# A change to a kernel

A Trainium2 kernel in raw Bass. Each change is traced through the code before it is run; then its result is given, and at the end why.

## The inputs

From the reference program:

~~~python
kernel_name = 'mk_prb_d2_jaxref_r8_631ba5'
~~~

The reference program's inputs, by name, type and shape:

~~~text
L0_attn_x: float32 [2, 1024, 128]
L0_attn_Wq: float32 [128, 128]
L0_attn_bq: float32 [128]
L0_attn_Wk: float32 [128, 128]
L0_attn_bk: float32 [128]
L0_attn_Wv: float32 [128, 128]
L0_attn_bv: float32 [128]
L0_attn_Wo: float32 [128, 128]
L0_attn_bo: float32 [128]
L0_ffn_Wr: float32 [8, 128]
L0_ffn_W1: float32 [8, 128, 512]
L0_ffn_b1: float32 [8, 512]
L0_ffn_W2: float32 [8, 512, 128]
L0_ffn_b2: float32 [8, 128]
L1_attn_Wq: float32 [1024, 128]
L1_attn_Wk: float32 [256, 128]
L1_attn_Wv: float32 [256, 128]
L1_attn_Wo: float32 [128, 1024]
L1_ffn_W_in: float32 [2040, 128]
L1_ffn_b_in: float32 [2040]
L1_ffn_W_out: float32 [128, 2040]
~~~

## The kernel

This version passes the check below. Parts that the changes do not touch are left out, as marked.

~~~python
import math
from contextlib import ExitStack
import numpy as np
import concourse.bass as bass
from concourse import mybir
ALU = mybir.AluOpType
ACT = mybir.ActivationFunctionType
AX = mybir.AxisListType
F32 = mybir.dt.float32
BF16 = mybir.dt.bfloat16
P = 128
B, S, D = 2, 1024, 128
NT = B * S // P
TB = S // P
CH = 512
# ... lines 16 to 19 left out
SHIFT0 = 64
NSH = 3
# ... lines 22 to 26 left out
VW1 = DH1 + 1
# ... lines 28 to 34 left out
class Chain:
    def __init__(self, eng, sem, start=0):
        self.eng, self.sem, self.start, self.n = eng, sem, start, 0
    def __call__(self, ins):
        ins.then_inc(self.sem, 1)
        self.n += 1
        self.eng.wait_ge(self.sem, self.start + self.n)
def is_at(n, value):
    return isinstance(n, int) and n == value
def wait(eng, sem, value):
    if not (isinstance(value, int) and value <= 0):
        eng.wait_ge(sem, value)
# ... lines 47 to 49 left out
    def sb(self, name, shape, dt=F32):
        return self.ctx.enter_context(self.nc.sbuf_tensor(f"{self.stage}_{name}", shape, dt))
    def ps(self, name, shape, dt=F32):
        return self.ctx.enter_context(self.nc.psum_tensor(f"{self.stage}_{name}", shape, dt))
    def sem(self, name):
        return self.ctx.enter_context(self.nc.semaphore(f"{self.stage}_{name}"))
def norm_rows(dve, chain, src, dst, stats, mv, rs, t1, var_ready, root_ready):
    for t in range(NT):
        last = dve.bn_stats(stats[:, t, :], src[:, t, :])
    chain(last)
    for t in range(NT):
        last = dve.bn_aggr(mv[:, t, :], stats[:, t, :])
# ... lines 62 to 73 left out
def project_layer0(nc, g):
    with ExitStack() as ctx:
# ... lines 76 to 91 left out
        ps_t = r.ps("ps_t", [P, 2, CH])
# ... lines 93 to 101 left out
        v_ready, v_kept, r_ready = r.sem("v_ready"), r.sem("v_kept"), r.sem("r_ready")
# ... lines 103 to 105 left out
        with nc.Block() as block:
            @block.sync
            def _(sp):
# ... lines 109 to 119 left out
                for w, order in enumerate(((0, 1, 0, 1, 2, 0), (0, 0, 1, 1, 0, 2))):
                    for b in range(B):
                        for s, part in enumerate(order):
                            sp.dma_start(g.d_stack0[w, b, :, s * DH0:(s + 1) * DH0, :],
                                         parts[:, w, part, b * S:(b + 1) * S]).then_inc(saved, 16)
                sp.wait_ge(saved, 16 * 2 * B * 6)
            @block.vector
            def _(dve):
                dve.memset(g.ones[:, :], 1.0).then_inc(ones_ready, 1)
# ... lines 129 to 145 left out
                for t in range(NT):
                    dve.wait_ge(v_ready, t + 1)
# ... lines 148 to 152 left out
            def _(act):
                act.wait_ge(var_ready, 1)
                act.activation(rs[:, 1, :], rs[:, 0, :], ACT.Sqrt).then_inc(root_ready, 1)
                for c in range(NCQ):
                    act.wait_ge(turned, c + 1)
                    act.activation(g.xnT[:, c * CH:(c + 1) * CH], ps_t[:, c % 2, :], ACT.Copy).then_inc(xnT_ready, 1)
# ... lines 159 to 173 left out
            def _(pe):
                pe.wait_ge(w_in, 16 * 12)
                for t in range(NT):
# ... lines 177 to 179 left out
                    last = pe.transpose(ps_t[:, (t // 4) % 2, (t % 4) * P:(t % 4 + 1) * P], xn[:, t, :], g.ident[:, :])
                    if t % 4 == 3:
                        last.then_inc(turned, 1)
# ... lines 183 to 190 left out
                for t in range(NT):
# ... lines 192 to 195 left out
                    pe.matmul(ps_v[:, t % 2, 0:P], g.ones[0:1, :], bv[0:1, :], start=False, stop=True).then_inc(v_ready, 1)
                for t in range(NT):
                    last = pe.matmul(ps_r[:, t, :], g.xnT[:, t * P:(t + 1) * P], wr[:, :], start=True, stop=True)
                last.then_inc(r_ready, 1)
def attend_layer0(nc, g):
    with ExitStack() as ctx:
        r = Room(nc, ctx, "a0")
        NQ = 4
        GR = 4
        GW = P // GR
        q = r.sb("q", [P, NQ, S], BF16)
# ... lines 207 to 212 stand in the diff
        shift = r.sb("shift", [P, 2, TB, NSH], BF16)
        PW = sum(S - j * P for j in range(TB))
        PO = [sum(S - a * P for a in range(j)) for j in range(TB)]
        prob = r.sb("prob", [P, 2, PW])
        oT = r.sb("oT", [P, S])
        osum = r.sb("osum", [P, TB, VW0])
        rec = r.sb("rec", [P, TB])
        ps_row = r.ps("ps_row", [P, 2, CH])
        ps_col = r.ps("ps_col", [P, 2, S])
        ps_out = r.ps("ps_out", [P, S])
        qk_in = [r.sem(f"qk_in{i}") for i in range(NQ)]
        blank, v_ready = r.sem("blank"), r.sem("v_ready")
        row_ready, row_read = r.sem("row_ready"), r.sem("row_read")
        shift_ready, step = r.sem("shift_ready"), r.sem("step")
# ... lines 227 to 232 stand in the diff
        NU = len(UNITS)
        CU = TB + 1
        STEPS = 4
        assert NU % 2 == 0 and CU % 2 == 1 and NH % NQ == 0
        def row_base(n):
            if is_at(n, 0):
                return NU
            if is_at(n, NH):
                return row_base(NH - 1) + 2
# ... lines 242 to 250 left out
        with nc.Block() as block:
            @block.sync
            def _(sp):
# ... lines 254 to 257 left out
                sp.wait_ge(blank, 2)
                for h in range(NQ):
                    load(h, h)
                with sp.Fori(1, NH // NQ) as i:
                    for h in range(NQ):
                        sp.wait_ge(col_ready, i * (NQ * CU) + (h - NQ + 1) * CU)
                        load(i * NQ + h, h)
            @block.gpsimd
            def _(pool):
                def values(n, p, first=False):
                    if not first:
# ... lines 269 to 280 stand in the diff
                    i, c = UNITS[u]
                    width = min(CH, (i + 1) * P - c * CH)
# ... lines 283 to 291 stand in the diff
                    last.then_inc(row_ready, 1)
                def pv(n, p, x):
                    bank = 0 if x == 1 else 1
                    if x == 0:
                        pe.wait_ge(v_ready, n + 1)
                        wait(pe, out_read, n)
                        pe.wait_ge(col_read, n * CU + (GR + 1))
                    if x == 2:
                        pe.wait_ge(col_read, n * CU + CU)
# ... lines 301 to 304 left out
                    for a in range(GR):
                        j = a if x < 2 else a + GR
                        lo, hi = max(j * P, bank * CH), (bank + 1) * CH
# ... lines 308 to 312 left out
                def section(n, i4, h):
                    p = h % 2
                    rows = not (is_at(n, NH - 1) or is_at(n, NH))
                    ahead = iter(range(NU if rows else 0))
                    def rows_ahead(count):
                        for u in [u for _, u in zip(range(count), ahead)]:
                            nh = (h + 1) % NQ
                            row_unit(n + 1, i4 + (h + 1) // NQ, nh, row_base(n) + u, u)
                    if not is_at(n, NH):
                        wait(pe, col_read, n * CU - 1)
# ... lines 323 to 326 left out
                        m.then_inc(col_ready, 1)
                    rows_ahead(2)
                    for j in range(TB):
                        if not is_at(n, NH):
                            wait(pe, col_read, n * CU + j)
                            if j == 0:
                                pe.wait_ge(col_read, n * CU + 1)
                            buf = (p + j + 1) % 2
                            n_q = S - j * P
                            for c in range(0, n_q, CH):
                                w = min(CH, n_q - c)
                                m = pe.matmul(ps_col[:, buf, c:c + w], k[:, h, j * P:(j + 1) * P],
                                              q[:, h, j * P + c:j * P + c + w], start=True, stop=True)
                                if c == 0:
# ... lines 341 to 347 stand in the diff
                    if not is_at(n, 0):
                        pe.wait_ge(out_read, n)
                        base = row_base(n) + (NU if rows else 0)
                        for x in range(2):
                            pe.wait_ge(row_read, base + (x - 1))
                            for i in range(4):
                                m = pe.transpose(ps_row[:, x, i * P:(i + 1) * P],
                                                 oT[:, (4 * x + i) * P:(4 * x + i + 1) * P], g.ident[:, :])
                            m.then_inc(row_ready, 1)
                pe.wait_ge(blank, 4)
# ... lines 358 to 361 left out
            def _(act):
                def section(n, i4, h):
                    p = h % 2
                    if not is_at(n, NH):
                        act.wait_ge(col_ready, n * CU + 1)
                        act.activation(q[SHIFT0:SHIFT0 + NSH, h, :], ps_col[0:NSH, p, :], ACT.Copy).then_inc(col_read, 1)
                    for j in range(TB):
                        if not is_at(n, NH):
                            act.wait_ge(col_ready, n * CU + (j + 2))
                            if j == 0:
                                wait(act, pv_done, n - 1)
                            act.activation(prob[:, p, PO[j]:PO[j] + S - j * P], ps_col[:, (p + j + 1) % 2, 0:S - j * P],
                                           ACT.Exp, scale=SCALE).then_inc(col_read, 1)
                        if j == 5 and not is_at(n, 0):
                            act.wait_ge(pv_done, n)
                            if not is_at(n, 1):
                                act.wait_ge(row_ready, row_base(n - 1) + (2 if is_at(n, NH) else NU + 2))
# ... lines 379 to 381 left out
            def _(dve):
                def peaks(n, p, base):
                    chain = Chain(dve, step, n * STEPS)
                    for u, (i, c) in enumerate(UNITS):
                        width = min(CH, (i + 1) * P - c * CH)
# ... lines 387 to 391 left out
                    wait(dve, col_ready, n * CU - (2 * CU - 1))
# ... lines 393 to 398 left out
                def keep(n, base):
                    wait(dve, kept, n)
                    for x in range(2):
                        dve.wait_ge(row_ready, base + (x + 1))
                        grouped = ps_row[:, x, :].rearrange("p (i a w) -> p i w a", a=GR, w=GW)[:, :, 0:VW0, :]
                        dve.tensor_reduce(osum[:, 4 * x:4 * x + 4, :], grouped, AX.X, ALU.add).then_inc(row_read, 1)
# ... lines 405 to 412 left out
                def section(n, i4, h):
                    rows = not (is_at(n, NH - 1) or is_at(n, NH))
# ... lines 415 to 418 left out
                set_up = Chain(dve, blank)
                dve.memset(q[:, :, :], 0.0)
                dve.memset(top[:, :, :], -3.0e38)
# ... lines 422 to 427 stand in the diff
def run_experts(nc, g):
    with ExitStack() as ctx:
        r = Room(nc, ctx, "ex")
# ... lines 431 to 444 left out
        with nc.Block() as block:
            @block.sync
            def _(sp):
# ... lines 448 to 453 left out
            def _(pe):
                pe.wait_ge(w_in, 48)
                def second(c, e, first):
# ... lines 457 to 479 left out
            def _(act):
                act.wait_ge(exp_in, 1)
                act.activation(pr[:, :, :], ta[:, :, :], ACT.Exp).then_inc(exp_out, 1)
# ... lines 483 to 496 left out
            def _(dve):
# ... lines 498 to 535 left out
def project_layer1(nc, g):
    with ExitStack() as ctx:
# ... lines 538 to 560 left out
        NQB = AHEAD + 2
        short = r.sb("short", [P, NQB, CH], BF16)
        keys = r.sb("keys", [P, B, KV1, TB, 2 * DH1 + 1], BF16)
        second = r.sb("second", [P, B, KV1, TB, P], BF16)
        kmean = r.sb("kmean", [P, B, KV1, TB], BF16)
        first = r.sb("first", [P, B, H1 // 2, TB, H1], BF16)
# ... lines 567 to 581 left out
        v_ready, v_kept = r.sem("v_ready"), r.sem("v_kept")
        q_ready, rot_a, rot_b, full_ready = r.sem("q_ready"), r.sem("rot_a"), r.sem("rot_b"), r.sem("full_ready")
        k_turned, k_kept, blank = r.sem("k_turned"), r.sem("k_kept"), r.sem("blank")
# ... lines 585 to 598 left out
        NU = len(UNITS)
# ... lines 600 to 602 left out
        with nc.Block() as block:
            @block.sync
            def _(sp):
# ... lines 606 to 624 left out
            def _(pe):
                pe.wait_ge(w_in, 16 * 10)
                def turn(t):
                    if t >= 2:
                        pe.wait_ge(oT_ready, 2 * (t - 1))
                    pe.transpose(ps_a[:, t % 2, 0:P], g.o0[:, t // TB, t % TB, :], g.ident[:, :])
                    pe.transpose(ps_a[0:NE, t % 2, P:2 * P], g.comb[:, t, :], g.ident[:, :]).then_inc(turned, 1)
# ... lines 632 to 688 left out
                def gather(u):
# ... lines 690 to 695 left out
                    for a in range(4):
                        last = pe.matmul(ps_b[0:H1, 1, a * P:(a + 1) * P], first[:, b, m, half * 4 + a, :],
# ... lines 698 to 735 left out
            def _(dve):
# ... lines 737 to 779 left out
                last = Chain(dve, done)
# ... lines 781 to 794 left out
            def _(pool):
                def add(v):
# ... lines 797 to 809 left out
                def place_means(b, n):
                    means = kmean[:, b, n, :].rearrange("p (m i h) -> p m i h", m=1, h=1).broadcast_to([P, 2, TB, H1])
                    mine = own[:, 2 * n:2 * n + 2, :].rearrange("p m (i h) -> p m i h", i=1).broadcast_to([P, 2, TB, H1])
                    pool.tensor_tensor(first[:, b, 2 * n:2 * n + 2, :, :], means, mine, ALU.mult).then_inc(first_ready, 1)
# ... lines 814 to 823 left out
            def _(act):
# ... lines 825 to 852 left out
                def shorten(u):
# ... lines 854 to 856 left out
                    act.activation(short[:, u % NQB, :], full[:, (NK + u) % NBUF, :], ACT.Copy).then_inc(short_ready, 1)
# ... lines 858 to 863 left out
                act.wait_ge(blank, 1)
# ... lines 865 to 878 left out
def attend_layer1(nc, g):
    with ExitStack() as ctx:
        r = Room(nc, ctx, "a1")
        NH = B * H1
# ... lines 883 to 886 left out
        NSC = 4
        AIM = AIM1
        STEADY = 16.0
# ... lines 890 to 906 stand in the diff
        below = r.sb("below", [P, PW])
        spare = r.sb("spare", [P, S])
        trash = r.sb("trash", [P, 2, S], BF16)
        kT = r.sb("kT", [P, 2, CH])
        v = r.sb("v", [P, 2, TB, VW1])
        oT = r.sb("oT", [P, S])
        wo = r.sb("wo", [VW1, H1, P + 1])
        short = r.sb("short", [P, PW], BF16)
        maskq = r.sb("maskq", [P, P], BF16)
        minus = r.sb("minus", [P, P], BF16)
# ... lines 917 to 942 left out
        verdict = r.sb("verdict", [P, TB + 1])
        flag = r.sb("flag", [1, TB + 1], mybir.dt.int32)
        again = r.sb("again", [P, ROUNDS, 8])
        thr = r.sb("thr", [P, TB])
        cutoff = r.sb("cutoff", [P, 2, TB])
        rec = r.sb("rec", [P, TB])
# ... lines 949 to 955 stand in the diff
        table_in, blank = r.sem("table_in"), r.sem("blank")
        s_ready, s_kept, step = r.sem("s_ready"), r.sem("s_kept"), r.sem("step")
        seeded, tallied, moved = r.sem("seeded"), r.sem("tallied"), r.sem("moved")
        found_ready, kinds, marked = r.sem("found_ready"), r.sem("kinds"), r.sem("marked")
        verdict_ready, flag_back, redo = r.sem("verdict_ready"), r.sem("flag_back"), r.sem("redo")
        cutoff_ready, gated = r.sem("cutoff_ready"), r.sem("gated")
        t_ready, t_read, pv_done = r.sem("t_ready"), r.sem("t_read"), r.sem("pv_done")
        oT_ready, proj_ready, x_kept, out_done = r.sem("oT_ready"), r.sem("proj_ready"), r.sem("x_kept"), r.sem("out_done")
        tick = r.sem("tick")
        def parts_of(n):
            if not isinstance(n, int):
                return True, True, True, True, True
            return n + 1 < NH, 0 <= n < NH, 1 <= n <= NH, 2 <= n <= NH + 1, 3 <= n <= NH + 2
# ... lines 969 to 976 left out
        def columns(h, i):
            return sc[:, h % NSC, OFF[i]:OFF[i] + (i + 1) * P]
# ... lines 979 to 981 left out
        with nc.Block() as block:
            @block.sync
            def _(sp):
# ... lines 985 to 1004 left out
                with sp.Fori(1, NH // 2 - 1) as i:
                    for p in range(2):
                        sp.wait_ge(s_ready, (i * 2 + p + 1) * TB)
                        load(i * 2 + 2 + p, p)
                        sp.wait_ge(pv_done, (i * 2 + p - 1) * TU)
                        load_v(i * 2 + p, p)
                for p in range(2):
                    sp.wait_ge(pv_done, (NH - 3 + p) * TU)
# ... lines 1013 to 1019 left out
            def _(pe):
                def scores(n, i2, p, j):
                    i = TILE[j]
                    if j == 0:
                        pe.wait_ge(qk_in[p], i2 * 32 + 32)
                    wait(pe, s_kept, n * TB + (j - 1))
                    width = (i + 1) * P
                    for c in range(0, width, CH):
                        w = min(CH, width - c)
                        pe.matmul(ps_s[:, j % 2, c:c + w], q[:, p, i * P:width], k[:, p, c:c + w],
                                  start=True, stop=True)
# ... lines 1031 to 1058 stand in the diff
                    if t == 0:
                        pe.wait_ge(oT_ready, n * 2 + 2)
                    if t == 6:
                        pe.wait_ge(x_kept, n * TB + 3)
                    weights = wo.rearrange("p h w -> p (h w)")[:, bass.ds((n % H1) * (P + 1), P + 1)]
# ... lines 1064 to 1077 stand in the diff
                    if ahead:
                        scores(n + 1, i2, p1, 2)
                    if leaving:
                        for t in range(6):
                            project(n - 3, t)
                    if ahead:
                        scores(n + 1, i2, p1, 3)
# ... lines 1085 to 1102 stand in the diff
            @block.gpsimd
            def _(pool):
                def seed(n, p):
                    pool.tensor_copy(search[:, p, 0:3, :], g.search.rearrange("p n k i -> p n (k i)")[
                        :, bass.ds(n, 1), 0:3 * TB].rearrange("p n (k i) -> p (n k) i", i=TB)).then_inc(seeded, 1)
                def section(n, i4, h):
                    ahead, _, sorting, _, _ = parts_of(n)
                    if sorting:
                        pool.sem_clear(tick)
                        wait(pool, marked, (n - 1) * EARLY)
# ... lines 1113 to 1115 left out
                        for j in range(EARLY):
# ... lines 1117 to 1121 left out
                            pool.wait_ge(kinds, (n - 1) * EARLY + (j + 1))
                            pool.tensor_tensor(lows(i), columns(h - 1, i), lows(i), ALU.mult).then_inc(marked, 1)
# ... lines 1124 to 1127 left out
            def _(act):
                def count(n, h, c, s):
# ... lines 1130 to 1137 left out
                    u = c * TB + s
                    wait(act, tallied, n * NTAL + (u - 1))
                    act.activation(trash[:, u % 2, 0:(i + 1) * P], columns(h, i), ACT.Sign,
# ... lines 1141 to 1158 stand in the diff
                    for x in range(2):
# ... lines 1160 to 1190 stand in the diff
            def _(dve):
                def section(n, i4, h):
                    ahead, counting, sorting, gating, leaving = parts_of(n)
                    p, p1 = h % 2, (h + 1) % 2
# ... lines 1195 to 1197 left out
                    def did(ins):
                        ins.then_inc(step, 1)
                        made[0] += 1
                        return made[0]
# ... lines 1202 to 1221 left out
                    def mark(i):
                        lane[i] = did(dve.scalar_tensor_tensor(lows(i), columns(hs, i), found[:, i:i + 1], columns(hs, i),
                                                               ALU.is_le, ALU.mult))
                    def sort(i, stage):
                        buf = lows(i)
                        if stage == 0 and i >= TB - EARLY:
                            dve.wait_ge(marked, (n - 1) * EARLY + (TB - i))
                            here()
                        else:
                            after(lane[i])
                        if stage == 0:
                            m = dve.max(sorted_[:, i, 0:8], buf)
                        elif stage == 1:
                            m = dve.match_replace(buf, sorted_[:, i, 0:8], buf, -3.0e38)
                        else:
                            m = dve.max(sorted_[:, i, 8:16], buf)
                        lane[i] = did(m)
                    def keep_scores(j):
                        i = TILE[j]
                        if j == 0:
                            wait(dve, t_ready, (n - 2) * TU)
                        wait(dve, s_kept, (n + 1) * TB + j)
                        dve.wait_ge(s_ready, (n + 1) * TB + (j + 1))
                        shift = g.search.rearrange("p n k i -> p n (k i)")[:, bass.ds(n + 1, 1), 3 * TB + i:3 * TB + i + 1]
                        dve.tensor_scalar(columns(h + 1, i), ps_s[:, j % 2, 0:(i + 1) * P],
                                          shift.rearrange("p n i -> p (n i)"), None, ALU.subtract, ALU.max,
# ... lines 1248 to 1254 stand in the diff
                        chain = Chain(dve, redo)
                        src = columns(hg, i)
                        chain(dve.max(again[:, 0, :], src))
# ... lines 1258 to 1263 left out
                        chain(dve.tensor_scalar(columns(hg, i), columns(hg, i), top, None, ALU.subtract))
                    def judge(number):
                        after(number)
# ... lines 1267 to 1273 stand in the diff
                                with dve.If(is_bad > 0):
                                    do_again(i)
                    def cut_off():
                        dve.scalar_tensor_tensor(cutoff[:, p, :], thr[:, :], STEEP, ceiling[:, :],
                                                 ALU.mult, ALU.min).then_inc(cutoff_ready, 1)
                    def shares(x):
                        lo, hi = ((0, 3), (3, 6), (6, 8))[x]
                        dve.wait_ge(proj_ready, (n - 3) * TB + hi)
                        here()
                        after(did(dve.reciprocal(rec[:, lo:hi], projected[PROJ[lo][0]][:, 0:hi - lo, P])))
                    def leave(x):
                        lo, hi = ((0, 3), (3, 6), (6, 8))[x]
                        out = g.x.rearrange("p (b t) d -> p b (t d)", b=B)
                        for t in range(lo, hi):
                            bank, a = PROJ[t]
                            xs = out[:, bass.ds((n - 3) // H1, 1), t * P:(t + 1) * P].rearrange("p b d -> p (b d)")
                            dve.scalar_tensor_tensor(xs, projected[bank][:, a, 0:P], rec[:, t:t + 1], xs, ALU.mult,
                                                     ALU.add).then_inc(x_kept, 1)
# ... lines 1292 to 1295 left out
                    if is_at(n, -1):
# ... lines 1297 to 1299 left out
                        dve.sem_inc(blank, 3)
                        dve.wait_ge(table_in, 16 * 7)
                        after(did(dve.tensor_scalar(wide_aim[:, :], wide[:, :], AIM, None, ALU.add)))
                    def first_move():
# ... lines 1304 to 1313 left out
                        dve.scalar_tensor_tensor(trials[:, p, 1, :], fac[:, :], -4.0 * AIM, base[:, p, :],
                                                 ALU.mult, ALU.add).then_inc(moved, 1)
# ... lines 1316 to 1319 left out
                    def second_move():
# ... lines 1321 to 1341 left out
                        number = did(dve.tensor_tensor(fac[:, :], fac[:, :], num[:, :], ALU.mult))
                        yield
                        after(number)
                        dve.scalar_tensor_tensor(trials[:, p, 2, :], fac[:, :], 8.0 * STEADY, trials[:, p, 1, :],
                                                 ALU.mult, ALU.add).then_inc(moved, 1)
                    first = first_move() if counting else iter(())
                    second = second_move() if counting else iter(())
# ... lines 1349 to 1444 stand in the diff
                        did(dve.tensor_scalar(bad[:, 0, :], peak[:, hs % NSC, :], FAR, None, ALU.is_ge))
                        after(made[0])
                        number = did(dve.tensor_reduce(thr[:, :], picked[:, :, :], AX.X, ALU.add))
                        did(dve.scalar_tensor_tensor(bad[:, 1, :], peak[:, hs % NSC, :], -FAR, bad[:, 0, :],
                                                     ALU.is_le, ALU.add))
                        after(made[0])
                        after(did(dve.scalar_tensor_tensor(bad[:, 2, :], thr[:, :], 0.0, hits[:, :],
                                                           ALU.is_le, ALU.subtract)))
                        after(did(dve.tensor_tensor(bad[:, 3, :], bad[:, 2, :], limit[:, :], ALU.min)))
                        after(did(dve.tensor_tensor(verdict[:, 0:TB], bad[:, 3, :], bad[:, 1, :], ALU.add)))
                        dve.tensor_reduce(verdict[:, TB:TB + 1], verdict[:, 0:TB], AX.X, ALU.add).then_inc(verdict_ready, 1)
# ... lines 1456 to 1458 left out
                dve.wait_ge(x_kept, NH * TB)
def walk_trees(nc, g):
    with ExitStack() as ctx:
# ... lines 1462 to 1472 left out
        ps_t = r.ps("ps_t", [P, 2, CH])
# ... lines 1474 to 1476 left out
        masked, t_ready, t_read, f_ready, f_read = (r.sem("masked"), r.sem("t_ready"), r.sem("t_read"), r.sem("f_ready"),
# ... lines 1478 to 1482 left out
        with nc.Block() as block:
            @block.sync
            def _(sp):
# ... lines 1486 to 1490 left out
            def _(pool):
# ... lines 1492 to 1501 left out
            def _(pe):
# ... lines 1503 to 1513 left out
                def outputs(t, p, first):
# ... lines 1515 to 1517 left out
                    def turn(x):
                        if not (first and p == 0 and x < 2):
                            pe.wait_ge(t_read, t * NCK + (x - 1))
                        for c in range(4 * x, min(4 * x + 4, NCH)):
                            w = P if c < NCH - 1 else LASTW
                            m = pe.transpose(ps_t[0:w, x % 2, (c % 4) * P:(c % 4 + 1) * P],
                                             act_v[:, p, c * P:c * P + w], g.ident[:, :])
                        m.then_inc(t_ready, 1)
# ... lines 1526 to 1546 left out
            def _(act):
# ... lines 1548 to 1573 left out
            def _(dve):
# ... lines 1575 to 1581 left out
                def walk(t, p):
# ... lines 1583 to 1588 left out
                    for d in range(DEPTH):
                        lo, nx = 2 ** d - 1, 2 ** (d + 1) - 1
# ... lines 1591 to 1601 left out
                def add(t):
# ... lines 1603 to 1623 left out
        g.ident = r.sb("ident", [P, P])
# ... lines 1625 to 1627 left out
        g.ones = r.sb("ones", [P, P])
# ... lines 1629 to 1684 left out
    for _ in range(60):
# ... lines 1686 to 1726 left out
~~~

## The check

Each version is built for the chip and then run in the instruction-level simulator with its race detector on. The run must end, and the outputs must be finite and agree with the reference within bounds. A version can fail by a data race, a semaphore race, a deadlock, NaN or inf, wrong values, a read of memory that it has not written, or a refusal by the build. The simulator fills memory that was never written with NaN and refuses most reads of bytes that still belong to an earlier tile.

## Change 1, to the kernel above

~~~diff
--- before.py
+++ after.py
@@ -207,6 +207,7 @@
         k = r.sb("k", [P, NQ, S], BF16)
         v = r.sb("v", [P, 2, TB, GW])
         nil = r.sb("nil", [P, CH], BF16)
+        none = r.sb("none", [P, S], BF16)
         top = r.sb("top", [P, TB, 2])
         peak = r.sb("peak", [P, TB])
         left = r.sb("left", [P, TB])
@@ -227,6 +228,7 @@
         col_ready, col_read = r.sem("col_ready"), r.sem("col_read")
         pv_done, out_read = r.sem("pv_done"), r.sem("out_read")
         rec_ready, kept = r.sem("rec_ready"), r.sem("kept")
+        cleared = r.sem("cleared")
         NH = B * H0
         SCALE = float(1.0 / (8.0 ** 0.5))
         UNITS = [(i, c) for i in range(TB) for c in range((i * P) // CH + 1)]
@@ -269,12 +271,23 @@
                         pool.wait_ge(pv_done, n - 1)
                     src = g.v0.rearrange("p n j w -> p n (j w)")[:, bass.ds(n, 1), :]
                     pool.tensor_copy(v[:, p, :, 0:VW0], src.rearrange("p o (j w) -> p (o j) w", w=VW0)).then_inc(v_ready, 1)
-                pool.wait_ge(blank, 3)
+                def clear(n, h):
+                    pool.wait_ge(v_ready, n + 2)
+                    pool.wait_ge(col_ready, n * CU + CU)
+                    pool.tensor_tensor(q[SHIFT0:SHIFT0 + NSH, h, :], none[SHIFT0:SHIFT0 + NSH, :],
+                                       none[SHIFT0:SHIFT0 + NSH, :], ALU.add).then_inc(cleared, 1)
+                    pool.wait_ge(cleared, n + 1)
+                pool.wait_ge(blank, 4)
                 values(0, 0, True)
                 values(1, 1, True)
-                with pool.Fori(1, NH // 2) as i:
-                    values(i * 2, 0)
-                    values(i * 2 + 1, 1)
+                clear(0, 0)
+                values(2, 0)
+                clear(1, 1)
+                values(3, 1)
+                with pool.Fori(1, NH // NQ) as i:
+                    for h in range(NQ):
+                        clear(i * NQ + (h - 2), (h + 2) % NQ)
+                        values(i * NQ + h, h % 2)
             @block.tensor
             def _(pe):
                 def row_unit(n, i4, h, unit, u):
@@ -283,9 +296,10 @@
                     diag = (i + 1) * P <= (c + 1) * CH
                     if u == 0:
                         pe.wait_ge(qk_in[h], i4 * 32 + 32)
+                        wait(pe, cleared, i4 * NQ + (h - NQ + 1))
                     wait(pe, row_read, unit - 1)
-                    last = pe.matmul(ps_row[:, u % 2, 0:width], q[0:SHIFT0, h, i * P:(i + 1) * P],
-                                     k[0:SHIFT0, h, c * CH:c * CH + width], start=True, stop=True)
+                    last = pe.matmul(ps_row[:, u % 2, 0:width], q[:, h, i * P:(i + 1) * P],
+                                     k[:, h, c * CH:c * CH + width], start=True, stop=True)
                     if diag:
                         last = pe.matmul(ps_row[:, u % 2, width - P:width], g.identb[:, :], g.maskq[:, :],
                                          start=False, stop=True, skip_group_check=True)
@@ -341,7 +355,7 @@
                                     m = pe.matmul(ps_col[:, buf, 0:P], g.identb[:, :], g.maskk[:, :],
                                                   start=False, stop=True, skip_group_check=True)
                             m.then_inc(col_ready, 1)
-                        rows_ahead(2 if j in (0, 2) else 1)
+                        rows_ahead(2)
                         if j in (0, 2, 4) and not is_at(n, 0):
                             pv(n - 1, 1 - p, j // 2)
                     rows_ahead(NU)
@@ -422,6 +436,7 @@
                 set_up(dve.memset(k[:, :, :], 0.0))
                 set_up(dve.memset(k[SHIFT0:SHIFT0 + NSH, :, :], 1.0))
                 set_up(dve.memset(v[:, :, :, :], 0.0))
+                dve.memset(none[:, :], 0.0)
                 set_up(dve.memset(nil[:, :], 0.0))
                 peaks(0, 0, 0)
                 heads(dve, section)
@@ -890,17 +905,19 @@
         LESS = 2 * TOPK - 0.25
         STEEP = 2.0 ** 60
         FAR = 80.0
-        EARLY = 2
+        EARLY = 3
         PW = sum((i + 1) * P for i in range(TB))
         OFF = [sum((a + 1) * P for a in range(i)) for i in range(TB)]
         TILE = [TB - 1 - j for j in range(TB)]
         HALF = TB // 2
-        CHUNKS = [(c, max(c, lo), lo + HALF) for lo in (HALF, 0) for c in range(lo + HALF)]
+        CHUNKS = ([((0, 0, 4),), ((1, 1, 4), (3, 3, 4))] + [((c, HALF, TB),) for c in range(5)]
+                  + [((5, 5, 8), (7, 7, 8)), ((6, 6, 8), (2, 2, 4))])
+        NARROW = 2
+        LAST = (2, 6)
+        GATES = [0, 1, 2, 3, 7, 6, 5, 4]
         TU = len(CHUNKS)
-        EARLY_CHUNKS = 2 * HALF
         NTAL = COUNTS * TB
         PROJ = [(t // 3, t % 3) for t in range(6)] + [(0, 0), (0, 1)]
-        assert TU % 2 == 0
         q = r.sb("q", [P, 2, S])
         k = r.sb("k", [P, 2, S])
         sc = r.sb("sc", [P, NSC, PW])
@@ -949,7 +966,6 @@
         ps_s = r.ps("ps_s", [P, 2, S])
         ps_t = r.ps("ps_t", [P, 2, CH])
         ps_o = r.ps("ps_o", [P, 2, CH])
-        ps_flag = ps_t[0:1, 0, 0:TB + 1]
         projected = [ps_o[:, x, 0:3 * (P + 1)].rearrange("p (t w) -> p t w", w=P + 1) for x in range(2)]
         qk_in = [r.sem(f"qk_in{i}") for i in range(2)]
         v_in = [r.sem(f"v_in{i}") for i in range(2)]
@@ -1031,28 +1047,33 @@
                     m = pe.matmul(ps_s[:, j % 2, width - P:width], g.identb[:, :], maskq[:, :],
                                   start=False, stop=True, skip_group_check=True)
                     m.then_inc(s_ready, 1)
-                def turn(n, h, x):
-                    c, lo, hi = CHUNKS[x]
+                def turn(n, h, u, x):
                     if x == 0:
                         pe.wait_ge(gated, n * TB + HALF)
-                    if x == EARLY_CHUNKS:
+                    if x == NARROW:
                         pe.wait_ge(gated, n * TB + TB)
                     wait(pe, t_read, n * TU + (x - 1))
-                    for a in range(hi - lo):
-                        i, out = lo + a, ps_t[:, x % 2, a * P:(a + 1) * P]
-                        pe.matmul(out, columns(h, i)[:, c * P:(c + 1) * P], g.ident[:, :], is_transpose=True,
-                                  start=True, stop=False)
-                        m = pe.matmul(out, short[:, OFF[i] + c * P:OFF[i] + (c + 1) * P], minus[:, :],
-                                      start=False, stop=True)
+                    a = 0
+                    for c, lo, hi in CHUNKS[x]:
+                        for i in range(lo, hi):
+                            out = ps_t[:, u % 2, a * P:(a + 1) * P]
+                            pe.matmul(out, columns(h, i)[:, c * P:(c + 1) * P], g.ident[:, :], is_transpose=True,
+                                      start=True, stop=False)
+                            m = pe.matmul(out, short[:, OFF[i] + c * P:OFF[i] + (c + 1) * P], minus[:, :],
+                                          start=False, stop=True)
+                            a += 1
                     m.then_inc(t_ready, 1)
-                def weigh(n, n2, p, x):
-                    c, lo, hi = CHUNKS[x]
+                def weigh(n, n2, p, u, x):
                     if x == 0:
                         wait(pe, x_kept, n * TB)
                         pe.wait_ge(v_in[p], n2 * 16 + 16)
                     pe.wait_ge(t_read, n * TU + (x + 1))
-                    m = pe.matmul(ps_o[0:VW1, lo // HALF, (lo % HALF) * P:CH],
-                                  v[:, p, c, :], kT[:, x % 2, 0:(hi - lo) * P], start=(c == 0), stop=(c == hi - 1))
+                    a = 0
+                    for c, lo, hi in CHUNKS[x]:
+                        b = a + hi - lo
+                        m = pe.matmul(ps_o[0:VW1, lo // HALF, (lo % HALF) * P:CH], v[:, p, c, :],
+                                      kT[:, u % 2, a * P:b * P], start=(c == 0), stop=(c == LAST[lo // HALF]))
+                        a = b
                     m.then_inc(pv_done, 1)
                 def project(n, t):
                     x, a = PROJ[t]
@@ -1064,14 +1085,10 @@
                     m = pe.matmul(projected[x][:, a, :], oT[0:VW1, t * P:(t + 1) * P], weights, start=True, stop=True)
                     m.then_inc(proj_ready, 1)
                 def section(n, i4, h):
-                    ahead, _, _, gating, leaving = parts_of(n)
+                    ahead, _, sorting, gating, leaving = parts_of(n)
                     late = not isinstance(n, int) or n + 2 < NH
                     p1 = (h + 1) % 2
                     i2 = i4 * 2 + (h + 1) // 2
-                    if gating:
-                        pe.wait_ge(verdict_ready, n - 1)
-                        wait(pe, t_read, (n - 2) * TU)
-                        pe.matmul(ps_flag, g.ones[:, 0:1], verdict[:, :], start=True, stop=True).then_inc(flag_back, 1)
                     if is_at(n, -1):
                         scores(0, 0, 0, 0)
                         scores(0, 0, 0, 1)
@@ -1085,18 +1102,23 @@
                     if leaving:
                         project(n - 3, 6)
                         project(n - 3, 7)
+                    odd = h % 2
                     if gating:
-                        turn(n - 2, h + 2, 0)
-                        turn(n - 2, h + 2, 1)
+                        turn(n - 2, h + 2, odd, 0)
+                        turn(n - 2, h + 2, odd + 1, 1)
                     for x in range(TU):
+                        if sorting and x == TU - 1:
+                            pe.wait_ge(verdict_ready, n)
+                            pe.matmul(ps_t[0:1, 1 - odd, 0:TB + 1], g.ones[:, 0:1], verdict[:, :], start=True,
+                                      stop=True).then_inc(flag_back, 1)
                         if gating:
-                            weigh(n - 2, i4 * 2 + h // 2 - 1, h % 2, x)
+                            weigh(n - 2, i4 * 2 + h // 2 - 1, h % 2, odd + x, x)
                             if x + 2 < TU:
-                                turn(n - 2, h + 2, x + 2)
-                        if ahead and x < HALF:
-                            scores(n + 1, i2, p1, HALF + x)
-                        if late and x in (9, 11):
-                            scores(n + 2, i4 * 2 + (h + 2) // 2, 1 - p1, x // 2 - 4)
+                                turn(n - 2, h + 2, odd + x, x + 2)
+                        if ahead and x in (0, 1, 3, 5):
+                            scores(n + 1, i2, p1, HALF + (x + 1) // 2)
+                        if late and x in (6, 7):
+                            scores(n + 2, i4 * 2 + (h + 2) // 2, 1 - p1, x - 6)
                 pe.wait_ge(blank, 3)
                 pe.wait_ge(table_in, 16 * 7)
                 sections(pe, section)
@@ -1141,18 +1163,16 @@
                                    scale=-1.0, bias=trials[:, p, c, i:i + 1],
                                    accum_out=balance[:, p, c, i:i + 1]).then_inc(tallied, 1)
                 def gate(n, h, j):
-                    i = TILE[j]
+                    i = GATES[j]
                     if j == 0:
                         act.wait_ge(cutoff_ready, n + 1)
                         wait(act, t_ready, n * TU)
                     act.activation(short[:, OFF[i]:OFF[i] + (i + 1) * P], columns(h, i), ACT.Relu, scale=-STEEP,
                                    bias=cutoff[:, h % 2, i:i + 1]).then_inc(gated, 1)
-                def weights(n, x):
-                    _, lo, hi = CHUNKS[x]
+                def weights(n, u, x):
                     act.wait_ge(t_ready, n * TU + (x + 1))
                     wait(act, pv_done, n * TU + (x - 1))
-                    w = (hi - lo) * P
-                    act.activation(kT[:, x % 2, 0:w], ps_t[:, x % 2, 0:w], ACT.Exp).then_inc(t_read, 1)
+                    act.activation(kT[:, u % 2, :], ps_t[:, u % 2, :], ACT.Exp).then_inc(t_read, 1)
                 def copy_out(n):
                     act.wait_ge(pv_done, n * TU + TU)
                     wait(act, proj_ready, n * TB)
@@ -1160,31 +1180,27 @@
                         act.activation(oT[0:VW1, x * CH:(x + 1) * CH], ps_o[0:VW1, x, :], ACT.Copy).then_inc(oT_ready, 1)
                 def section(n, i4, h):
                     _, counting, _, gating, leaving = parts_of(n)
+                    odd = h % 2
                     for s in range(TB):
                         if counting:
                             count(n, h, 0, s)
-                        if leaving and s == 1:
+                        if leaving and s == 2:
                             copy_out(n - 3)
                     if gating:
-                        for j in range(HALF):
+                        for j in range(TB):
                             gate(n - 2, h + 2, j)
                     for s in range(TB):
                         if counting:
                             count(n, h, 1, s)
                         if gating and s % 2:
-                            weights(n - 2, s // 2)
+                            weights(n - 2, odd + s // 2, s // 2)
                     if gating:
-                        for j in range(HALF, TB):
-                            gate(n - 2, h + 2, j)
-                        weights(n - 2, HALF)
+                        weights(n - 2, odd + HALF, HALF)
                     for s in range(TB):
                         if counting:
                             count(n, h, 2, s)
                         if gating and s % 2:
-                            weights(n - 2, HALF + 1 + s // 2)
-                    if gating:
-                        for x in range(2 * HALF + 1, TU):
-                            weights(n - 2, x)
+                            weights(n - 2, odd + HALF + 1 + s // 2, HALF + 1 + s // 2)
                 act.wait_ge(blank, 3)
                 sections(act, section)
             @block.vector
@@ -1248,7 +1264,7 @@
                                           accum_out=peak[:, (h + 1) % NSC, i:i + 1]).then_inc(s_kept, 1)
                     def flags():
                         dve.wait_ge(flag_back, n - 1)
-                        return did(dve.tensor_scalar(flag[:, TB:TB + 1], ps_flag[:, TB:TB + 1], float(TB * P), None, ALU.add))
+                        return did(dve.tensor_scalar(flag[:, TB:TB + 1], ps_t[0:1, p, TB:TB + 1], float(TB * P), None, ALU.add))
                     def do_again(i):
                         w = (i + 1) * P
                         dve.sem_clear(redo)
@@ -1267,7 +1283,7 @@
                         any_bad = dve.value_load(flag[0:1, TB:TB + 1], min_val=0, max_val=8 * TB * P)
                         with dve.If(any_bad > 0):
                             dve.sem_clear(redo)
-                            Chain(dve, redo)(dve.tensor_scalar(flag[:, 0:TB], ps_flag[:, 0:TB], float(P), None, ALU.add))
+                            Chain(dve, redo)(dve.tensor_scalar(flag[:, 0:TB], ps_t[0:1, p, 0:TB], float(P), None, ALU.add))
                             do_again(0)
                             for i in range(1, TB):
                                 is_bad = dve.value_load(flag[0:1, i:i + 1], min_val=0, max_val=8 * P)
@@ -1349,96 +1365,94 @@
                     if sorting:
                         tally()
                         split_tally()
-                    if gating:
-                        flagged = flags()
                     if ahead:
                         keep_scores(0)
                         keep_scores(1)
+                    if sorting:
+                        mark(4)
+                    if gating:
+                        flagged = flags()
+                    if sorting:
+                        mark(3)
                     if gating:
                         judge(flagged)
                         after(made[0])
                         cut_off()
+                    next(first, None)
+                    if sorting:
+                        mark(2)
+                    next(first, None)
                     if leaving:
                         shares(0)
+                    next(first, None)
+                    if leaving:
                         shares(1)
                         leave(0)
+                    for _ in first:
+                        pass
+                    if leaving:
                         leave(1)
-                    if sorting:
-                        mark(5)
-                    next(first, None)
                     if ahead:
                         keep_scores(2)
-                    next(first, None)
                     if sorting:
-                        mark(4)
-                    next(first, None)
-                    if sorting:
-                        mark(3)
-                    next(first, None)
+                        mark(1)
+                        sort(4, 0)
+                        mark(0)
+                        sort(3, 0)
+                        sort(4, 1)
+                        sort(3, 1)
                     if leaving:
                         shares(2)
                         leave(2)
-                    if sorting:
-                        mark(2)
-                        sort(5, 0)
-                        mark(1)
-                        sort(4, 0)
-                        mark(0)
-                    for _ in first:
-                        pass
-                    if sorting:
-                        sort(5, 1)
-                        sort(4, 1)
                     if ahead:
                         keep_scores(3)
                     if sorting:
-                        sort(5, 2)
-                        sort(3, 0)
                         sort(4, 2)
-                        sort(3, 1)
                         sort(2, 0)
+                        sort(3, 2)
+                        sort(2, 1)
+                        sort(7, 0)
+                        sort(2, 2)
                     if ahead:
                         keep_scores(4)
                     if sorting:
-                        sort(3, 2)
-                        sort(7, 0)
-                        sort(2, 1)
+                        sort(7, 1)
+                        sort(1, 0)
+                        sort(7, 2)
+                        sort(1, 1)
+                        sort(6, 0)
                     next(second, None)
                     if sorting:
-                        sort(7, 1)
+                        sort(6, 1)
                     next(second, None)
                     if ahead:
                         keep_scores(5)
                     next(second, None)
                     if sorting:
-                        sort(2, 2)
-                    next(second, None)
-                    if sorting:
-                        sort(1, 0)
+                        sort(1, 2)
                     next(second, None)
                     if sorting:
                         sort(0, 0)
                     next(second, None)
                     if sorting:
-                        sort(1, 1)
+                        sort(0, 1)
+                    next(second, None)
+                    if sorting:
+                        sort(0, 2)
                     for _ in second:
                         pass
-                    if sorting:
-                        sort(7, 2)
                     if ahead:
                         keep_scores(6)
                     if sorting:
-                        sort(6, 0)
-                        sort(0, 1)
-                        sort(1, 2)
+                        sort(6, 2)
+                        sort(5, 0)
                     if ahead:
                         keep_scores(7)
                     if sorting:
-                        sort(6, 1)
-                        sort(0, 2)
+                        sort(5, 1)
                         rank = found2[:, :].rearrange("p (s o) -> p s o", o=1).broadcast_to([P, TB, NB])
                         number = did(dve.tensor_tensor(hit[:, :, :], iota[:, :, :], rank, ALU.is_equal))
-                        sort(6, 2)
+                        sort(5, 2)
                         after(made[0])
                         did(dve.tensor_reduce(hits[:, :], hit[:, :, :], AX.X, ALU.add))
                         number = did(dve.tensor_tensor(picked[:, :, :], hit[:, :, :], sorted_[:, :, :], ALU.mult))
~~~

### Trace

1. Hunks in order.
- Layer 0: new SBUF tile `none` [P, S] bf16; new semaphore `cleared`.
- Pool: new `clear(n, h)` zeroes `q[64:67, h]`; start wait becomes `blank >= 4`; loop regrouped by NQ.
- `row_unit`: waits on `cleared`, contracts over all 128 partitions of q and k.
- `rows_ahead(2)` on every j; memset of `none`.
- Layer 1: EARLY 3, CHUNKS become 9 groups (TU = 9), NARROW, LAST, GATES; `ps_flag` removed.
- `turn` and `weigh` take a separate bank index u for `ps_t` and `kT`.
- Flag matmul moves to x == TU-1, into `ps_t[0:1, 1 - odd]`.
- PE `scores` schedule; ACT gate order, `weights(n, u, x)`; DVE reads flags from `ps_t[0:1, p]`; DVE order reshuffled.

2. Is `none` written before Pool reads it? The `set_up` chain on `blank`: one left-out link, then k=1.0, v, nil. `pe.wait_ge(blank, 4)` in the passing code fits nil as the fourth. The memset of `none` is issued on DVE just ahead of the nil memset, and Pool waits `blank >= 4`. The Trainium skill (PSUM page) gives VectorE's queue as strict FIFO, so the nil increment covers it. The operands start at partition 64 in SBUF, legal for Pool.

3. `clear` against readers and writers of `q[64:67, h]`. `clear(n)` waits `col_ready >= n*9 + 9`, the last column matmul of head n; matmuls complete in program order (the Trainium skill, PSUM page), so every PE read of head n's slot is done. ACT's shift write for head n precedes the column matmuls through `pe.wait_ge(col_read, n * CU + 1)`. `row_unit` for head m = i4*4+h waits `cleared >= m - 3`, which is the clear of head m-4, the same slot. ACT's next shift write follows `col_ready` of head m, after those row units. Slot in the loop: i=1, h=0 gives `clear(2, 2)`; h=3 gives `clear(5, 1)`. Correct. The last clear is head NH-3; the last needed is NH-5. Whether `load` writes partitions 64:67 lies in left-out lines.

4. Can Pool deadlock? Order: clear(0), values(2), clear(1), values(3), clear(2), values(4). `values(n)` waits `pv_done >= n-1`, i.e. pv(n-2), issued in PE section n-1, which needs only `v_ready >= n-1`. PE section n needs `cleared >= n-2`, clear(n-3), whose waits are met in section n-3. No cycle. With NU = 12, `rows_ahead(2)` exhausts the units by j=4; DVE `peaks` consumes them, waiting only on older `col_ready`.

5. CHUNKS coverage. Widths in blocks: x0 4; x1 3+1; x2..x6 4 each; x7 3+1; x8 2+2. Every chunk fills 512 columns, so the full-width Exp reads only written PSUM. Bank 0 of `ps_o` gets c=0 (start), 1, 3, then 2 at x8 (LAST 2). Bank 1 gets c=0..4, 5, 7, 6 (LAST 6). All pairs c ≤ i appear once. Chunks 0,1 need tiles 0..3, the first four GATES (`gated >= n*8+4`); x=2 waits for all eight.

6. Bank parity. For head m=n-2, chunk x: `weights` and `weigh` use (odd+x)%2; `turn` for chunk x+2 uses u = odd+x, the same parity. Across heads, chunk 8 of head m uses bank odd and chunk 0 of head m+1 uses 1-odd, so banks alternate with the global count. `t_read >= n*TU + x-1` and `pv_done >= n*TU + x-1` still mean "two chunks ago". ACT issues weights x=0..3, 4, 5..8: nine increments, matching TU.

7. The flag matmul in section n writes `ps_t[0:1, 1-odd, 0:9]`. Chunk 7 used that bank; `weigh(7)` waited `t_read >= (n-2)*9+8` just before, so ACT has finished with it. ACT's chunk 8 reads the other bank. Counts: sorting holds for n=1..NH, so `flag_back` reaches n after section n; `flags()` in section n+1 waits n, with p = (h+1)%2 = 1-odd. Right bank.

8. Who overwrites that bank next? `turn(·, 0)` of section n+1, bank odd' = 1-odd. It waits `gated >= ·+4`, which follows `cutoff_ready`, incremented by `cut_off()` after `judge(flagged)` and `after(made[0])`. Both DVE reads are therefore ordered first. The previous DVE reads of the other-parity flag are older still.

9. Is `verdict` overwritten before PE reads it? PE reads verdict n late in its section n. DVE rewrites it at the end of section n+1, after `flags()` waited `flag_back >= n`. For n=1, section 2 is gating, so the wait exists.

10. Cross-engine cycle test on the earlier flag matmul. PE at x=8 of section n needs DVE to finish section n. DVE needs `s_ready` for keep_scores(4..7): HALF+(x+1)//2 for x=0,1,3,5 gives 4,5,6,7, all issued before x=8. Each `scores(j)` waits `s_kept` of j-2; x=6,7 wait on keep_scores 6 and 7 of head n+1, both before the verdict. DVE `shares(2)` needs project 6,7, which follow `scores(3)` (needs keep_scores(1)) and `x_kept >= n*8+3` (leave(0), earlier). ACT weights 0..3 interleave with count round 1, which needs `first_move`; it is drained before `leave(1)`, and `shares(0)`, `shares(1)` ahead of it need `copy_out` in ACT round 0. ACT gates need `cut_off`, which needs PE's flag from the section before. `weigh(0)` waits `x_kept` for all leaves, issued before keep_scores(3). Weights 5..8 interleave with round 2, needing `second_move`; DVE reaches its end after keep_scores(5), requiring PE x=1, i.e. `t_read` of chunk 1 from round 1. keep_scores(7) needs weigh(5), satisfied at round 2, s=1. `second_move`'s own waits are left out.

11. `short` and `sc` reuse. All eight gates now come together; `gate` j=0 waits `t_ready >= n*TU`, all turns of the previous head, the only PE readers of `short`. `keep_scores(0)` now precedes `flags()`; it writes slot (h+1)%4 after `t_ready >= (n-2)*TU`, which frees head n-3's slot, while `do_again` works on head n-2's.

12. EARLY = 3. Pool marks tiles 7,6,5 if i follows TILE; `sort(5,0)` waits `marked >= (n-1)*3 + 3`; DVE marks 4..0, and each tile gets stages 0,1,2 in order. The producer of `kinds` lies in lines 1117 to 1121, left out.

13. Weighing. No printed count disagrees and no printed access lacks an ordering. The riskiest new access is the flag sharing a `ps_t` bank with chunk 0 of the next head, closed by `pe.wait_ge(gated, n * TB + HALF)` behind `cut_off()`; next is `none`, closed by `pool.wait_ge(blank, 4)`. Remaining risk is a race in the reshuffled DVE order through left-out lines. The forecast is a pass.

Verdict before the run: it passes the check (chance of passing: 62 in 100).

### Result

The version passed the check. It also gave the right result on a Trainium2 chip.

## Why change 1 passed

A near version failed with a data race:

~~~text
PsumBankConflict: PSUM bank conflict (core 0): DVE READ(a1_ps_s) and the earlier PE WRITE(a1_ps_s) both use PSUM bank 3, partitions 0-31, and nothing orders them: the earlier instruction is PE instruction #4299 and engine DVE is only synchronized with PE instructions through #4298.
Prior Instruction I-7331 :  PE Matmult wait:S[a1_verdict_ready]>=1 out=[dt.float32@a1_ps_s_set+2032:[[2048, 1], [1, 9]]] in=[dt.float32@a1_verdict_set:[[9, 128], [1, 9]], dt.float32@g_ones_set:[[128, 128], [1, 1]]] start_tensor_calc=True stop_tensor_calc=True tile_size=(128, 32) tile_position=(0, 0)  update:S[a1_flag_back]++1
[cut]
~~~

From that version to this one:

~~~diff
--- before.py
+++ after.py
@@ -967,5 +967,4 @@
         ps_t = r.ps("ps_t", [P, 2, CH])
         ps_o = r.ps("ps_o", [P, 2, CH])
-        ps_flag = ps_s[0:1, 1, S - 16:S - 16 + TB + 1]
         projected = [ps_o[:, x, 0:3 * (P + 1)].rearrange("p (t w) -> p t w", w=P + 1) for x in range(2)]
         qk_in = [r.sem(f"qk_in{i}") for i in range(2)]
@@ -1074,5 +1073,5 @@
                         b = a + hi - lo
                         m = pe.matmul(ps_o[0:VW1, lo // HALF, (lo % HALF) * P:CH], v[:, p, c, :],
-                                      kT[:, u % 2, a * P:b * P], start=(c == 0), stop=(c in LAST))
+                                      kT[:, u % 2, a * P:b * P], start=(c == 0), stop=(c == LAST[lo // HALF]))
                         a = b
                     m.then_inc(pv_done, 1)
@@ -1111,5 +1110,6 @@
                         if sorting and x == TU - 1:
                             pe.wait_ge(verdict_ready, n)
-                            pe.matmul(ps_flag, g.ones[:, 0:1], verdict[:, :], start=True, stop=True).then_inc(flag_back, 1)
+                            pe.matmul(ps_t[0:1, 1 - odd, 0:TB + 1], g.ones[:, 0:1], verdict[:, :], start=True,
+                                      stop=True).then_inc(flag_back, 1)
                         if gating:
                             weigh(n - 2, i4 * 2 + h // 2 - 1, h % 2, odd + x, x)
@@ -1265,5 +1265,5 @@
                     def flags():
                         dve.wait_ge(flag_back, n - 1)
-                        return did(dve.tensor_scalar(flag[:, TB:TB + 1], ps_flag[:, TB:TB + 1], float(TB * P), None, ALU.add))
+                        return did(dve.tensor_scalar(flag[:, TB:TB + 1], ps_t[0:1, p, TB:TB + 1], float(TB * P), None, ALU.add))
                     def do_again(i):
                         w = (i + 1) * P
@@ -1284,5 +1284,5 @@
                         with dve.If(any_bad > 0):
                             dve.sem_clear(redo)
-                            Chain(dve, redo)(dve.tensor_scalar(flag[:, 0:TB], ps_flag[:, 0:TB], float(P), None, ALU.add))
+                            Chain(dve, redo)(dve.tensor_scalar(flag[:, 0:TB], ps_t[0:1, p, 0:TB], float(P), None, ALU.add))
                             do_again(0)
                             for i in range(1, TB):
~~~

The weakest place is the flag matmul, now issued at `x == TU - 1`, while DVE is starting its next section. The rule comes from the Trainium skill's PSUM page: two engines on one bank and quadrant collide even on disjoint columns. The message applies the same rule.

The near version wrote the flag to `ps_s[0:1, 1, S - 16:S - 16 + TB + 1]`. That is offset 1024 + 1008 = 2032, the `a1_ps_s_set+2032` of I-7331, in bank 3. The DVE read is likely `keep_scores(1)`. It reads columns 0:896 of buffer 1, so it reaches bank 3. It waits for PE only on `s_ready`, and it stands before `flags()`. PE issues those scores at x = 7, directly before the flag matmul, which fits #4298 against #4299.

This version writes `ps_t[0:1, 1 - odd, 0:TB + 1]`, the bank of chunk 7, and orders it three ways:
- ACT has left that bank, because `weigh` at x = 7 waited `pe.wait_ge(t_read, n * TU + (x + 1))`.
- DVE reads the flag only after `dve.wait_ge(flag_back, n - 1)`.
- The next `turn` into the bank waits `pe.wait_ge(gated, n * TB + HALF)`, and the gates wait on `cutoff_ready`, which `cut_off()` raises after `judge(flagged)`.

The trace in hindsight. Steps 7 and 8 decided it.

Step 2 is false in "one left-out link": the link is printed, `set_up(dve.memset(k[:, :, :], 0.0))`, and nil is the fourth. Step 2 also took queue order as completion order for `none`; the detector accepted it and the chip result was right.

Step 4 is false in "needs only `v_ready >= n-1`": `pv` also waits on `out_read` and `col_read`.

Steps 3 (`load`), 4 (the waits of `peaks`), 10 (`second_move`), 11 (`hg`) and 12 (`kinds`, Pool's tile order) rested on left-out lines. The pass settles those and the DVE reorder doubt for these inputs.

To carry over. When a small matmul output is moved into a PSUM tile that is already in use, work out its bank and find a wait that orders it against every other engine's access to that bank, before and after the write. Unused columns of a busy bank give no protection.
